# A change to a kernel

A Trainium2 kernel in raw Bass. Each change is traced through the code before it is run; then its result is given, and at the end why.

## The inputs

From the reference program:

~~~python
kernel_name = 'mk_prb_d1_jaxref_r4_89203e'
_drawn_inputs = setup_inputs
def setup_inputs(seed: int=0):
    np.random.seed(seed)
    _w = jnp.asarray
    def _L0_attn_setup():
        import jax, jax.numpy as jnp
        import numpy as np
        B, T, D, P, ALPHA, PR = (4, 1024, 256, 128, 4, 64)
        key = jax.random.key(seed)
        ks = jax.random.split(key, 9)
        g = lambda k, shape, scale: jax.random.normal(k, shape, jnp.float32) * scale
        return {'x': jax.random.normal(ks[0], (B, T, D), jnp.float32), 'W_toP': g(ks[1], (D, P), D ** (-0.5)), 'W_U': g(ks[2], (D, P, ALPHA), D ** (-0.5)), 'W_F': g(ks[3], (D, P), D ** (-0.5)), 'W_V': g(ks[4], (P, ALPHA), 1.0), 'W_lam': g(ks[5], (P, PR), P ** (-0.5)), 'B_mat': g(ks[6], (P, PR), P ** (-0.5)), 'C_mat': g(ks[7], (PR, P), PR ** (-0.5)), 'W_fromP': g(ks[8], (P, D), P ** (-0.5))}
    _L0_attn_in = _L0_attn_setup()
    def _L0_ffn_setup():
        import jax, jax.numpy as jnp
        import numpy as np
        def _bitlinear(x, w_latent):
            scale = jax.lax.stop_gradient(jnp.clip(jnp.mean(jnp.abs(w_latent), axis=1, keepdims=True), 1e-05, None))
            tern = jnp.clip(jnp.round(w_latent / scale), -1.0, 1.0)
            w = w_latent + jax.lax.stop_gradient(tern - w_latent)
            return x @ (w * scale).T
        key = jax.random.key(seed)
        ks = jax.random.split(key, 6)
        dim, hidden, rank = (256, 1024, 16)
        B, S = (4, 1024)
        x = jax.random.normal(ks[0], (B, S, dim), dtype=jnp.float32)
        w_fc = 0.02 * jax.random.normal(ks[1], (hidden, dim), dtype=jnp.float32)
        w_proj = 0.02 * jax.random.normal(ks[2], (dim, hidden), dtype=jnp.float32)
        u = 0.02 * jax.random.normal(ks[3], (hidden, rank), dtype=jnp.float32)
        v = 0.02 * jax.random.normal(ks[4], (rank, dim), dtype=jnp.float32)
        fast_b = jax.random.normal(ks[5], (rank, rank), dtype=jnp.float32)
        gate = jnp.float32(0.05)
        return {'x': x, 'fast_b': fast_b, 'w_fc': w_fc, 'w_proj': w_proj, 'u': u, 'v': v, 'gate': gate}
    _L0_ffn_in = _L0_ffn_setup()
    _d = {'L0_attn_x': _L0_attn_in['x'], 'L0_attn_W_toP': _L0_attn_in['W_toP'], 'L0_attn_W_U': _L0_attn_in['W_U'], 'L0_attn_W_F': _L0_attn_in['W_F'], 'L0_attn_W_V': _L0_attn_in['W_V'], 'L0_attn_W_lam': _L0_attn_in['W_lam'], 'L0_attn_B_mat': _L0_attn_in['B_mat'], 'L0_attn_C_mat': _L0_attn_in['C_mat'], 'L0_attn_W_fromP': _L0_attn_in['W_fromP'], 'L0_ffn_fast_b': _L0_ffn_in['fast_b'], 'L0_ffn_w_fc': _L0_ffn_in['w_fc'], 'L0_ffn_w_proj': _L0_ffn_in['w_proj'], 'L0_ffn_u': _L0_ffn_in['u'], 'L0_ffn_v': _L0_ffn_in['v'], 'L0_ffn_gate': _L0_ffn_in['gate']}
    _x0 = _d['L0_attn_x']
    _d['L0_attn_x'] = jax.random.normal(jax.random.fold_in(jax.random.key(seed), 1), (16, 1024, 256), dtype=_x0.dtype)
    del _x0
    return _d
def setup_inputs(seed=0):
    import zlib
    import numpy as np
    out = dict(_drawn_inputs(seed))
    spreads = {}
    factors = {'L0_ffn_fast_b': 8.0,
     'L0_ffn_w_fc': 6.575,
     'L0_ffn_w_proj': 5.217,
     'L0_ffn_u': 8.0,
     'L0_ffn_v': 8.0,
     'L0_attn_W_F': 8.0,
     'L0_attn_W_lam': 3.539}
    for name, (base, spread) in spreads.items():
        noise = np.random.default_rng([zlib.crc32(name.encode()), seed]).standard_normal(out[name].shape)
        drawn = base * np.exp(spread * noise) if base else spread * noise
        out[name] = jnp.asarray(drawn.astype(out[name].dtype))
    for name, factor in factors.items():
        out[name] = (out[name] * factor).astype(out[name].dtype)
    return out
~~~

## The kernel

This version passes the check below. Parts that the changes do not touch are left out, as marked.

~~~python
from contextlib import ExitStack
import concourse.bass as bass
from concourse import mybir
F32 = mybir.dt.float32
F32R = mybir.dt.float32r
I32 = mybir.dt.int32
ALU = mybir.AluOpType
ACT = mybir.ActivationFunctionType
AX = mybir.AxisListType
P = 128
TOK = 512
CH = TOK // P
# ... lines 13 to 19 left out
def at(tile, per, more):
    value = tile * per + more
    return max(value, 0) if isinstance(value, int) else value
def ring_dma(tile, slot, ring):
    return at(tile, 16 // ring, 16 - slot * 16 // ring)
def build(nc, x, W_toP, W_U, W_F, W_V, W_lam, B_mat, C_mat, W_fromP, fast_b, w_fc, w_proj, u, v, gate, out):
    NB, T, D = x.shape
    HID = w_fc.shape[0]
    PR = W_lam.shape[1]
    R = fast_b.shape[0]
    AL = W_V.shape[1]
    NT = NB * T // TOK
    TPS = T // TOK
    KD = D // P
    H = HID // P
# ... lines 35 to 37 left out
    with ExitStack() as ctx:
        def sb(name, shape, dt=F32):
            return ctx.enter_context(nc.sbuf_tensor(name, shape, dt))
        def sem(name):
            return ctx.enter_context(nc.semaphore(name))
        wfc_nat = sb("wfc_nat", [P, H, D])
        wpj_nat = sb("wpj_nat", [P, KD, HID])
# ... lines 45 to 47 left out
        wf_nat = sb("wf_nat", [P, KD, P])
        wlam_nat = sb("wlam_nat", [P, PR])
        b_nat = sb("b_nat", [P, PR])
        cc_nat = sb("cc_nat", [P, P])
        wfrom_nat = sb("wfrom_nat", [P, D])
        fb_nat = sb("fb_nat", [R, R])
        u_nat = sb("u_nat", [P, H, R])
# ... lines 55 to 60 stand in the diff
        wt_h = sb("wt_h", [P, KD, P], F32R)
        wt_l = sb("wt_l", [P, KD, P], F32R)
        wf_h = sb("wf_h", [P, KD, P], F32R)
        wf_l = sb("wf_l", [P, KD, P], F32R)
        uz_h = sb("uz_h", [P, KD, P], F32R)
        uz_l = sb("uz_l", [P, KD, P], F32R)
        wlam_h = sb("wlam_h", [P, PR], F32R)
        wlam_l = sb("wlam_l", [P, PR], F32R)
        cc_h = sb("cc_h", [P, P], F32R)
        cc_l = sb("cc_l", [P, P], F32R)
        wfrom_h = sb("wfrom_h", [P, D], F32R)
        wfrom_l = sb("wfrom_l", [P, D], F32R)
        s1 = sb("s1", [P, H])
        s2 = sb("s2", [P, KD])
        s1_half = sb("s1_half", [P, H])
        s1_neg = sb("s1_neg", [P, H])
        s2_half = sb("s2_half", [P, KD])
        s2_neg = sb("s2_neg", [P, KD])
# ... lines 79 to 86 stand in the diff
        wfromT = sb("wfromT", [P, KD, P])
        uT = sb("uT", [R, HID])
        low_nat = sb("low_nat", [P, H, R])
        low_hr = sb("low_hr", [P, H, R], F32R)
        low_rep = sb("low_rep", [P, H, P])
        xbuf = sb("xbuf", [P, UNROLL, CH, D])
        stats = sb("stats", [P, CH, 6])
        mean = sb("mean", [P, CH])
        m_dif = sb("m_dif", [P, CH])
        var_eps = sb("var_eps", [P, CH])
        var_half = sb("var_half", [P, CH])
        c_half, c_quarter, c_minus_half, c_three_half, c_count, c_eps = (
            sb(f"c_{n}", [P, CH]) for n in ("half", "quarter", "minus_half", "three_half", "count", "eps"))
# ... lines 100 to 115 left out
        q_h = sb("q_h", [P, QR, TOK], F32R)
        q_l = sb("q_l", [P, QR, TOK], F32R)
        yT = sb("yT", [P, KD, TOK])
        obuf = sb("obuf", [P, 2, CH, D])
        bank = [ctx.enter_context(nc.psum_tensor(f"bank{n}", [P, TOK], F32)) for n in range(8)]
        p_bank = bank[0:2]
        y_bank = bank[2:4]
        m_bank = bank[4:8]
        w_loaded = {n: sem(f"w_loaded_{n}") for n in ("fc", "proj", "top", "u", "small")}
        x_loaded = [sem(f"x_loaded{n}") for n in range(UNROLL)]
# ... lines 126 to 139 stand in the diff
        pool_steps = sem("pool_steps")
        rstd_done = sem("rstd_done")
        xn_done = sem("xn_done")
        xT_ready = sem("xT_ready")
        xTh_done = sem("xTh_done")
        xTl_done = sem("xTl_done")
# ... lines 146 to 158 left out
        th_done = sem("th_done")
        tl_done = sem("tl_done")
        p_ready = sem("p_ready")
        r_done = sem("r_done")
        q_done = sem("q_done")
# ... lines 164 to 173 stand in the diff
                tile_steps(i, i)
            with eng.Fori(1, NT // UNROLL - 1) as turn:
                for k in range(UNROLL):
                    tile_steps(turn * UNROLL + k, k)
            for k in range(UNROLL):
                tile_steps(NT - UNROLL + k, k)
        def is_tile(i, n):
            return isinstance(i, int) and i == n
        @block.sync
        def _(sp):
            sp.dma_start(xbuf[:, 0, :, :], x_t[0]).then_inc(x_loaded[0], 16)
            sp.dma_start(wfc_nat[:, :, :], w_fc.rearrange("(h p) d -> p h d", p=P)).then_inc(w_loaded["fc"], 16)
            sp.dma_start(wpj_nat[:, :, :], w_proj.rearrange("(g p) h -> p g h", p=P)).then_inc(w_loaded["proj"], 16)
# ... lines 187 to 201 left out
            sp.wait_ge(added, 2 * NT)
            sp.dma_start(out_t[NT - 1], obuf[:, (NT - 1) % 2, :, :]).then_inc(stored[(NT - 1) % 2], 16)
            for n in range(2):
                sp.wait_ge(stored[n], 16 * NT // 2)
        @block.gpsimd
        def _(pool):
            pool.memset(ident[:, :], 0.0).then_inc(ident_ready, 1)
            pool.wait_ge(ident_ready, 1)
            pool.affine_select(out=ident[:, :], in_=ident[:, :], compare_op=ALU.not_equal, fill=1.0,
                               base=0, pattern=[[-1, P]], channel_multiplier=1).then_inc(ident_ready, 1)
            for tile, value in ((c_half, 0.5), (c_quarter, 0.25), (c_minus_half, -0.5), (c_three_half, 1.5),
# ... lines 213 to 219 stand in the diff
                steps = [0]
                def link(ins):
                    steps[0] += 1
                    ins.then_inc(pool_steps, 1)
                    pool.wait_ge(pool_steps, at(i, POOL_STEPS, steps[0]))
                tt = pool.tensor_tensor
                pool.wait_ge(bn_done, at(i, CH, CH))
                pool.wait_ge(xn_done, at(i, CH, 0))
                tt(mean[:, :], stats[:, :, 1], stats[:, :, 4], ALU.add)
                tt(m_dif[:, :], stats[:, :, 1], stats[:, :, 4], ALU.subtract)
# ... lines 230 to 236 left out
                tt(var_half[:, :], var_eps[:, :], c_minus_half[:, :], ALU.mult).then_inc(var_done, 1)
                pool.wait_ge(guess_done, at(i, 1, 1))
                for n in range(NEWTON):
                    link(tt(newton[:, :], rstd[:, :], rstd[:, :], ALU.mult))
                    link(tt(newton[:, :], newton[:, :], var_half[:, :], ALU.mult))
                    link(tt(newton[:, :], newton[:, :], c_three_half[:, :], ALU.add))
                    ins = tt(rstd[:, :], rstd[:, :], newton[:, :], ALU.mult)
                    if n < NEWTON - 1:
                        link(ins)
                    else:
                        ins.then_inc(rstd_done, 1)
                assert steps[0] == POOL_STEPS
            def fg_low(i):
# ... lines 250 to 258 stand in the diff
                if not is_tile(i, NT - 1):
                    fg_low(i + 1)
            run_tiles(pool, tile_steps)
        @block.scalar
        def _(act):
            act.dma_start(wtop_nat[:, :, :], W_toP.rearrange("(k p) n -> p k n", p=P)).then_inc(w_loaded["top"], 16)
            act.dma_start(wu_nat[:, :, :], W_U.rearrange("(k p) n a -> p k (n a)", p=P)).then_inc(w_loaded["u"], 16)
            act.dma_start(wv_all[:, :], W_V.rearrange("n a -> (n a)").rearrange("(o m) -> o m", o=1)
                          .broadcast_to([P, P * AL])).then_inc(w_loaded["small"], 16)
            act.dma_start(wf_nat[:, :, :], W_F.rearrange("(k p) n -> p k n", p=P)).then_inc(w_loaded["small"], 16)
            act.dma_start(wlam_nat[:, :], W_lam).then_inc(w_loaded["small"], 16)
            act.dma_start(b_nat[:, :], B_mat).then_inc(w_loaded["small"], 16)
            act.dma_start(cc_nat[0:PR, :], C_mat).then_inc(w_loaded["small"], 16)
            act.dma_start(cc_nat[PR:P, :], C_mat).then_inc(w_loaded["small"], 16)
            act.dma_start(wfrom_nat[:, :], W_fromP).then_inc(w_loaded["small"], 16)
            act.dma_start(fb_nat[:, :], fast_b).then_inc(w_loaded["small"], 16)
            act.dma_start(u_nat[:, :, :], u.rearrange("(h p) r -> p h r", p=P)).then_inc(w_loaded["small"], 16)
            act.dma_start(v_nat[:, :], v).then_inc(w_loaded["small"], 16)
            act.dma_start(gate_all[:, :], gate.broadcast_to([P, 1])).then_inc(w_loaded["small"], 16)
            def t_high(i):
                act.wait_ge(t_ready, at(i, 1, 1))
                act.wait_ge(q_used, at(i, H, 1 - H))
                act.activation(t_h[:, :], m_bank[1][:, :], ACT.Copy).then_inc(th_done, 1)
            def xT_high(i, k):
                for half in range(KD):
                    act.wait_ge(xT_ready, at(i, KD, half + 1))
                    act.wait_ge(p_ready, at(i, H, -H))
                    act.activation(xT_h[:, k % 2, half, :], m_bank[half][:, :], ACT.Copy).then_inc(xTh_done, 1)
# ... lines 287 to 292 left out
            def z_high(i, k):
                act.wait_ge(uz_ready, at(i, 1, 1))
                act.wait_ge(p_ready, at(i, H, -H))
                act.activation(z_st[PR:P, k % 2, :], m_bank[0][PR:P, :], ACT.Copy).then_inc(zh_done, 1)
            def decay(i):
                act.wait_ge(laml_ready, at(i, 1, 1))
                act.wait_ge(scan_done, at(i, 1, 0))
                act.activation(lam[:, :], m_bank[2][0:PR, :], ACT.Sigmoid).then_inc(lam_done, 1)
            def relu(i, h):
                act.wait_ge(p_ready, at(i, H, h + 1))
                act.wait_ge(q_done, at(i, H, h - 1))
                act.activation(r_buf[:, h % 2, :], p_bank[h % 2][:, :], ACT.Relu,
                               scale=s1[:, h:h + 1]).then_inc(r_done, 1)
            def square(i, h):
                act.wait_ge(r_done, at(i, H, h + 1))
                act.wait_ge(ql_done, at(i, H, h + 1 - QR))
                act.activation(q_buf[:, h % QR, :], r_buf[:, h % 2, :], ACT.Square).then_inc(q_done, 1)
# ... lines 310 to 339 stand in the diff
            run_tiles(act, tile_steps)
            y_scaled(NT - 1)
        @block.vector
        def _(dve):
            links = [0]
            def link(ins):
                links[0] += 1
                ins.then_inc(prep_dve, 1)
                dve.wait_ge(prep_dve, links[0])
# ... lines 349 to 353 left out
            def guess(i):
                dve.wait_ge(var_done, at(i, 1, 1))
                dve.tensor_scalar(rstd[:, :].bitcast(I32), var_eps[:, :].bitcast(I32), -0.5, RSQRT_BITS,
                                  ALU.mult, ALU.add).then_inc(guess_done, 1)
            def norm(i, k, chunks):
                dve.wait_ge(rstd_done, at(i, 1, 1))
                dve.wait_ge(xT_ready, at(i, KD, 0))
                for c in chunks:
                    dve.tensor_scalar(xn[:, c, :], xbuf[:, k % UNROLL, c, :], mean[:, c:c + 1],
                                      rstd[:, c:c + 1], ALU.subtract, ALU.mult).then_inc(xn_done, 1)
            def xT_low(i, k):
                for half in range(KD):
                    dve.wait_ge(xTh_done, at(i, KD, half + 1))
                    dve.tensor_tensor(xT_l[:, k % 2, half, :], m_bank[half][:, :], xT_h[:, k % 2, half, :],
                                      ALU.subtract).then_inc(xTl_done, 1)
            def z_low(i, k):
                dve.wait_ge(zh_done, at(i, 1, 1))
                rows = slice(PR + 2 * R, P)
                dve.tensor_tensor(z_st[rows, k % 2, :], m_bank[0][rows, :], z_st[rows, k % 2, :],
                                  ALU.subtract).then_inc(zl_done, 1)
            def t_low(i):
                dve.wait_ge(th_done, at(i, 1, 1))
                dve.tensor_tensor(t_l[:, :], m_bank[1][:, :], t_h[:, :], ALU.subtract).then_inc(tl_done, 1)
            def scan(i, k):
                dve.wait_ge(uz_ready, at(i, 1, 1))
                dve.wait_ge(lam_done, at(i, 1, 1))
                before = 0.0
                if k % TPS:
                    before = s_seq[:, (k - 1) % 2, TOK - 1:TOK]
                dve.tensor_tensor_scan(s_seq[:, k % 2, :], lam[:, :], m_bank[0][0:PR, :], before,
                                       ALU.mult, ALU.add).then_inc(scan_done, 1)
                dve.wait_ge(scan_done, at(i, 1, 1))
                dve.wait_ge(t_ready, at(i, 1, 0))
                dve.tensor_copy(s_st[0:PR, :], s_seq[:, k % 2, :]).then_inc(sh_done, 1)
                dve.wait_ge(sh_done, at(i, 1, 1))
                dve.tensor_tensor(s_st[PR:P, :], s_seq[:, k % 2, :], s_st[0:PR, :],
                                  ALU.subtract).then_inc(sl_done, 1)
            def split_q(i, h):
                dve.wait_ge(q_done, at(i, H, h + 1))
                dve.wait_ge(q_used, at(i, H, h + 1 - QR))
                dve.tensor_copy(q_h[:, h % QR, :], q_buf[:, h % QR, :]).then_inc(qh_done, 1)
                dve.wait_ge(qh_done, at(i, H, h + 1))
                dve.tensor_tensor(q_l[:, h % QR, :], q_buf[:, h % QR, :], q_h[:, h % QR, :],
                                  ALU.subtract).then_inc(ql_done, 1)
            def add_residual(i, k):
                dve.wait_ge(stored[k % 2], at(i, 8, 16 - 8 * (k % 2) - 16))
                for j in range(2):
                    dve.wait_ge(oT_ready, at(i, 2, j + 1))
                    cs = slice(2 * j, 2 * j + 2)
# ... lines 403 to 434 stand in the diff
            for kd in range(KD):
                ins = dve.tensor_tensor(wu_nat[:, kd, :], wu_nat[:, kd, :], wv_all[:, :], ALU.mult)
            link(ins)
            link(dve.tensor_reduce(wt_nat[:, :, :], wu_nat[:, :, :].rearrange("p k (n a) -> p (k n) a", a=AL),
# ... lines 439 to 487 stand in the diff
                if n % 2 == 0:
                    ins = dve.tensor_copy(low_rep[:, :, cols], low_hr[:, :, :])
# ... lines 490 to 526 stand in the diff
                    if h == 6 and not last:
                        scan(i + 1, k + 1)
                    if h == 7 and two_more:
# ... lines 530 to 535 stand in the diff
            def split3(dst, parts, start, stop):
                n = 0
                for wh, wl, mh, ml in parts:
                    for w, m in ((wh, mh), (wh, ml), (wl, mh)):
                        ins = pe.matmul(dst, w, m, start=start and n == 0, stop=stop and n == 3 * len(parts) - 1)
                        n += 1
                return ins
            def turn_x(i):
                pe.wait_ge(xn_done, at(i, CH, CH))
                for half in range(KD):
                    if half == 0:
                        pe.wait_ge(scan_done, at(i, 1, 0))
                        pe.wait_ge(zl_done, at(i, 1, 0))
                    else:
                        pe.wait_ge(tl_done, at(i, 1, 0))
                    for c in range(CH):
                        ins = pe.transpose(m_bank[half][:, c * P:(c + 1) * P], xn[:, c, half * P:(half + 1) * P],
                                           ident[:, :])
                    ins.then_inc(xT_ready, 1)
# ... lines 555 to 557 left out
            def gate_product(i, k):
                pe.wait_ge(xTl_done, at(i, KD, KD))
                pe.wait_ge(lam_done, at(i, 1, 0))
                split3(m_bank[2][:, :], xparts(wf_h, wf_l, k), True, True).then_inc(f_ready, 1)
            def uz_product(i, k):
                pe.wait_ge(xTl_done, at(i, KD, KD))
                split3(m_bank[0][:, :], xparts(uz_h, uz_l, k), True, True).then_inc(uz_ready, 1)
            def decay_product(i):
                pe.wait_ge(fgl_done, at(i, 1, 1))
                split3(m_bank[2][0:PR, :], [(wlam_h[:, :], wlam_l[:, :], fg_h[:, :], fg_l[:, :])],
                       True, True).then_inc(laml_ready, 1)
            def t_product(i, k):
                pe.wait_ge(xTl_done, at(i, KD, KD))
                pe.wait_ge(added, at(i, 2, -3))
                split3(m_bank[1][:, :], xparts(wt_h, wt_l, k), True, False)
            def c_product(i):
                pe.wait_ge(sl_done, at(i, 1, 1))
                pe.matmul(m_bank[1][:, :], cc_h[:, :], s_st[:, :], start=False, stop=False)
# ... lines 576 to 583 stand in the diff
                pe.wait_ge(r_done, at(i, H, h - 1))
                if h == 0:
                    pe.wait_ge(zl_done, at(i, 1, 1))
                dst = p_bank[h % 2][:, :]
                cols = slice(h * P, (h + 1) * P)
                for kd in range(KD):
                    for m in (xT_h, xT_l):
                        pe.matmul(dst, tern1[:, kd, cols], m[:, k % 2, kd, :], start=(kd == 0 and m is xT_h), stop=False)
                pe.matmul(dst, low_st[:, cols], z_st[:, k % 2, :], start=False, stop=True).then_inc(p_ready, 1)
            def project(i, h):
                pe.wait_ge(ql_done, at(i, H, h + 1))
                for g in range(KD):
                    for m in (q_h, q_l):
                        ins = pe.matmul(y_bank[g][:, :], tern2[:, h, g * P:(g + 1) * P], m[:, h % QR, :],
# ... lines 598 to 604 stand in the diff
                    else:
                        pe.wait_ge(added, at(i, 2, 0))
                    for n in range(2):
                        c = 2 * j + n
                        for g in range(KD):
# ... lines 610 to 697 stand in the diff
                        if h == 6:
                            t_product(i + 1, k + 1)
                        if h == 7:
                            c_product(i + 1)
# ... lines 702 to 732 left out
~~~

## The check

Each version is built for the chip and then run in the instruction-level simulator with its race detector on. The run must end, and the outputs must be finite and agree with the reference within bounds. A version can fail by a data race, a semaphore race, a deadlock, NaN or inf, wrong values, a read of memory that it has not written, or a refusal by the build. The simulator fills memory that was never written with NaN and refuses most reads of bytes that still belong to an earlier tile. The race detector takes semaphore waits and drains, with what follows from them, as order. Queue order serves between TensorE's matmuls and transposes, except in the row-tile case below; on another engine it does not order a compute instruction's write after an earlier compute instruction's read, whatever the distance. It also counts as data races, when nothing orders them, two engines on one PSUM bank and 32-partition quadrant, reads included; two matmuls from different row tiles of one tiling mode into one bank and quadrant; and two Pool instructions in which different Q7 cores both read or both write the same 16 partitions, the cores being counted from each operand's start partition. A wait on an engine's compute instruction covers its earlier compute instructions. Most reads of SBUF or PSUM bytes last written under another tensor's name are refused, padding included.

## Change 1, to the kernel above

~~~diff
--- before.py
+++ after.py
@@ -55,6 +55,8 @@
         v_nat = sb("v_nat", [R, D])
         gate_all = sb("gate_all", [P, 1])
         ident = sb("ident", [P, P])
+        ident_r = sb("ident_r", [P, P], F32R)
+        minus_r = sb("minus_r", [P, P], F32R)
         tern1 = sb("tern1", [P, KD, HID], F32R)
         tern2 = sb("tern2", [P, H, D], F32R)
         low_st = sb("low_st", [P, HID], F32R)
@@ -79,8 +81,11 @@
         s2_inv = sb("s2_inv", [P, KD])
         s1_inv = sb("s1_inv", [P, H])
         gate_s1 = sb("gate_s1", [P, H])
-        t1_nat = sb("t1_nat", [P, H, D])
-        t2_nat = sb("t2_nat", [P, KD, HID])
+        over1 = sb("over1", [P, H, D], F32R)
+        under1 = sb("under1", [P, H, D], F32R)
+        over2 = sb("over2", [P, KD, HID], F32R)
+        under2 = sb("under2", [P, KD, HID], F32R)
+        abs_out = sb("abs_out", [P, HID])
         wt_nat = sb("wt_nat", [P, KD, P])
         wtT = sb("wtT", [P, D])
         uz_nat = sb("uz_nat", [P, KD, P])
@@ -126,14 +131,25 @@
         stored = [sem(f"stored{n}") for n in range(2)]
         ident_ready = sem("ident_ready")
         zeros_ready = sem("zeros_ready")
+        ident_r_ready = sem("ident_r_ready")
+        abs1_done = sem("abs1_done")
+        abs2_done = sem("abs2_done")
+        s2_ready = sem("s2_ready")
+        split_hi = sem("split_hi")
+        split_lo = sem("split_lo")
+        uz_h_done = sem("uz_h_done")
+        wfrom_h_done = sem("wfrom_h_done")
+        low_h_done = sem("low_h_done")
         prep_pe = sem("prep_pe")
-        prep_out = sem("prep_out")
+        prep_act = sem("prep_act")
+        prep_vec = sem("prep_vec")
         prep_dve = sem("prep_dve")
         t1_ready = sem("t1_ready")
         t2_ready = sem("t2_ready")
         wt_ready = sem("wt_ready")
         low_ready = sem("low_ready")
-        weights_ready = sem("weights_ready")
+        wt_split = sem("wt_split")
+        uz_split = sem("uz_split")
         bn_done = sem("bn_done")
         var_done = sem("var_done")
         guess_done = sem("guess_done")
@@ -164,10 +180,24 @@
         qh_done = sem("qh_done")
         ql_done = sem("ql_done")
         q_used = sem("q_used")
-        y_done = sem("y_done")
+        y0_done = sem("y0_done")
+        y1_done = sem("y1_done")
         oT_ready = sem("oT_ready")
         added = sem("added")
-        PREP_BANKS = 17
+        prep_banks = [bank[n] for n in (0, 1, 2, 3, 7)]
+        readers = ["act",
+                   "vec",
+                   "act",
+                   "act", "act",
+                   "vec",
+                   "vec",
+                   "vec"] + ["act"] * 10
+        LOW_STEP, T1_STEP, LST_STEP, T2_STEP = 6, 8, 12, 14
+        def prep_bank(step):
+            return prep_banks[step % len(prep_banks)]
+        def wait_read(eng, step):
+            who = readers[step]
+            eng.wait_ge(prep_act if who == "act" else prep_vec, readers[:step + 1].count(who))
         block = ctx.enter_context(nc.Block())
         def run_tiles(eng, tile_steps):
             for i in range(UNROLL):
@@ -213,7 +243,6 @@
                                 (c_count, 1.0 / D), (c_eps, EPS)):
                 ins = pool.memset(tile[:, :], value)
             ins.then_inc(ident_ready, 1)
-            pool.wait_ge(ident_ready, 3)
             pool.memset(low_rep[:, :, 0:PR], 0.0).then_inc(zeros_ready, 1)
             pool.memset(z_st[0:PR, :, :].bitcast(F32), 0.0).then_inc(zeros_ready, 1)
             def moments_of(i):
@@ -250,9 +279,13 @@
                 pool.wait_ge(fgh_done, at(i, 1, 1))
                 pool.wait_ge(laml_ready, at(i, 1, 0))
                 pool.tensor_tensor(fg_l[:, :], fg[:, :], fg_h[:, :], ALU.subtract).then_inc(fgl_done, 1)
+            pool.wait_ge(ident_ready, 3)
             moments_of(0)
+            pool.wait_ge(split_hi, 3)
+            for lo, hi, of in ((wf_l, wf_h, wf_nat), (wlam_l, wlam_h, wlam_nat), (cc_l, cc_h, cc_nat)):
+                pool.tensor_tensor(lo[:], of[:], hi[:], ALU.subtract).then_inc(split_lo, 1)
+            fg_low(0)
             moments_of(1)
-            fg_low(0)
             def tile_steps(i, k):
                 if not (isinstance(i, int) and i + 2 >= NT):
                     moments_of(i + 2)
@@ -310,30 +343,75 @@
             def y_scaled(i):
                 act.wait_ge(q_used, at(i, H, H))
                 act.wait_ge(oT_ready, at(i, 2, 0))
-                for half in range(KD):
-                    act.activation(yT[:, half, :], y_bank[half][:, :], ACT.Copy,
-                                   scale=s2[:, half:half + 1]).then_inc(y_done, 1)
+                act.activation(yT[:, 0, :], y_bank[0][:, :], ACT.Copy, scale=s2[:, 0:1]).then_inc(y0_done, 1)
+            act.wait_ge(w_loaded["fc"], 16)
+            for h in range(H):
+                if h:
+                    act.wait_ge(abs1_done, h)
+                act.activation(abs_out[:, 0:D], wfc_nat[:, h, :], ACT.Abs, accum_out=s1[:, h:h + 1]).then_inc(abs1_done, 1)
+            act.wait_ge(w_loaded["small"], 16 * 11)
+            for hi, of in ((wf_h, wf_nat), (wlam_h, wlam_nat), (cc_h, cc_nat)):
+                act.activation(hi[:], of[:], ACT.Copy).then_inc(split_hi, 1)
+            act.wait_ge(w_loaded["proj"], 16)
+            act.wait_ge(abs1_done, H)
+            for g in range(KD):
+                if g:
+                    act.wait_ge(abs2_done, g)
+                act.activation(abs_out[:, :], wpj_nat[:, g, :], ACT.Abs, accum_out=s2[:, g:g + 1]).then_inc(abs2_done, 1)
+            act.wait_ge(ident_ready, 3)
+            act.activation(ident_r[:, :], ident[:, :], ACT.Copy)
+            act.activation(minus_r[:, :], ident[:, :], ACT.Copy, scale=-1.0).then_inc(ident_r_ready, 1)
+            def written(step):
+                act.wait_ge(prep_pe, step + 1)
+                return prep_bank(step)
+            b = written(0)
+            act.activation(uz_nat[:, :, PR:P], b[:, 0:KD * 4 * R].rearrange("p (k n) -> p k n", k=KD),
+                           ACT.Copy).then_inc(prep_act, 1)
+            b = written(2)
+            act.wait_ge(s2_ready, 1)
+            for g in range(KD):
+                ins = act.activation(wfromT[:, g, :], b[:, g * P:(g + 1) * P], ACT.Copy, scale=s2_inv[:, g:g + 1])
+            ins.then_inc(prep_act, 1)
+            for n in range(2):
+                b = written(3 + n)
+                act.activation(uT[:, n * TOK:(n + 1) * TOK], b[0:R, :], ACT.Copy).then_inc(prep_act, 1)
+            wait_read(act, 5)
+            wait_read(act, 0)
+            act.activation(uz_h[:, :, :], uz_nat[:, :, :], ACT.Copy).then_inc(uz_h_done, 1)
+            wait_read(act, LOW_STEP)
+            act.activation(low_hr[:, :, :], low_nat[:, :, :], ACT.Copy).then_inc(low_h_done, 1)
+            b = written(7)
+            act.activation(wfrom_h[:, :], b[:, 0:D], ACT.Copy).then_inc(wfrom_h_done, 1)
             xT_high(0, 0)
-            act.wait_ge(weights_ready, 1)
             gates(0)
             z_high(0, 0)
+            for n in range(4):
+                b = written(T1_STEP + n)
+                act.activation(tern1[:, n // 2, (n % 2) * TOK:(n % 2 + 1) * TOK], b[:, :], ACT.Copy).then_inc(prep_act, 1)
             decay(0)
+            for n in range(2):
+                b = written(LST_STEP + n)
+                act.activation(low_st[:, n * TOK:(n + 1) * TOK], b[:, :], ACT.Copy).then_inc(prep_act, 1)
+            for n in range(4):
+                b = written(T2_STEP + n)
+                act.activation(tern2[:, 2 * n:2 * n + 2, :], b[:, :].rearrange("p (h o) -> p h o", h=2),
+                               ACT.Copy).then_inc(prep_act, 1)
             def tile_steps(i, k):
                 last = is_tile(i, NT - 1)
                 for h in range(H):
                     if h == 0:
                         t_high(i)
-                    relu(i, h)
-                    if h == 1 and not last:
-                        xT_high(i + 1, k + 1)
                     if h == 2 and not is_tile(i, 0):
                         y_scaled(i - 1)
+                    relu(i, h)
                     square(i, h)
                     if last:
                         continue
-                    if h == 2:
+                    if h == 1:
+                        xT_high(i + 1, k + 1)
+                    if h == 3:
                         gates(i + 1)
-                    if h == 3:
+                    if h == 4:
                         z_high(i + 1, k + 1)
                     if h == 5:
                         decay(i + 1)
@@ -403,32 +481,11 @@
                     dve.tensor_tensor(obuf[:, k % 2, cs, :],
                                       m_bank[1 + 2 * j][:, :].rearrange("p (c d) -> p c d", c=2),
                                       xbuf[:, k % UNROLL, cs, :], ALU.add).then_inc(added, 1)
+            def y_scaled(i):
+                dve.wait_ge(q_used, at(i, H, H))
+                dve.wait_ge(oT_ready, at(i, 2, 0))
+                dve.tensor_scalar(yT[:, 1, :], y_bank[1][:, :], s2[:, 1:2], None, ALU.mult).then_inc(y1_done, 1)
             moments(0, 0)
-            guess(0)
-            norm(0, 0, range(CH))
-            dve.wait_ge(w_loaded["fc"], 16)
-            link(dve.tensor_reduce(s1[:, :], wfc_nat[:, :, :], AX.X, ALU.add, apply_absolute_value=True))
-            link(dve.tensor_scalar(s1[:, :], s1[:, :], 1.0 / D, 1e-5, ALU.mult, ALU.max))
-            dve.tensor_scalar(s1_half[:, :], s1[:, :], 0.5, None, ALU.mult)
-            link(dve.tensor_scalar(s1_neg[:, :], s1[:, :], -0.5, None, ALU.mult))
-            for h in range(H):
-                ins = dve.tensor_scalar(t1_nat[:, h, :], wfc_nat[:, h, :], s1_neg[:, h:h + 1], None, ALU.is_lt)
-            link(ins)
-            for h in range(H):
-                dve.scalar_tensor_tensor(out=t1_nat[:, h, :], in0=wfc_nat[:, h, :], scalar=s1_half[:, h:h + 1],
-                                         in1=t1_nat[:, h, :], op0=ALU.is_gt, op1=ALU.subtract).then_inc(t1_ready, 1)
-            dve.wait_ge(w_loaded["proj"], 16)
-            link(dve.tensor_reduce(s2[:, :], wpj_nat[:, :, :], AX.X, ALU.add, apply_absolute_value=True))
-            link(dve.tensor_scalar(s2[:, :], s2[:, :], 1.0 / HID, 1e-5, ALU.mult, ALU.max))
-            dve.tensor_scalar(s2_half[:, :], s2[:, :], 0.5, None, ALU.mult)
-            dve.reciprocal(s2_inv[:, :], s2[:, :])
-            link(dve.tensor_scalar(s2_neg[:, :], s2[:, :], -0.5, None, ALU.mult))
-            for g in range(KD):
-                ins = dve.tensor_scalar(t2_nat[:, g, :], wpj_nat[:, g, :], s2_neg[:, g:g + 1], None, ALU.is_lt)
-            link(ins)
-            for g in range(KD):
-                dve.scalar_tensor_tensor(out=t2_nat[:, g, :], in0=wpj_nat[:, g, :], scalar=s2_half[:, g:g + 1],
-                                         in1=t2_nat[:, g, :], op0=ALU.is_gt, op1=ALU.subtract).then_inc(t2_ready, 1)
             dve.wait_ge(w_loaded["top"], 16)
             dve.wait_ge(w_loaded["u"], 16)
             dve.wait_ge(w_loaded["small"], 16 * 11)
@@ -439,49 +496,41 @@
                                    AX.X, ALU.add))
             dve.tensor_tensor(wt_nat[:, :, :], wt_nat[:, :, :], wtop_nat[:, :, :], ALU.add).then_inc(wt_ready, 1)
             dve.wait_ge(wt_ready, 1)
-            for hi, of in ((wt_h, wt_nat), (wf_h, wf_nat), (wlam_h, wlam_nat), (cc_h, cc_nat)):
-                ins = dve.tensor_copy(hi[:], of[:])
-            link(ins)
-            for lo, hi, of in ((wt_l, wt_h, wt_nat), (wf_l, wf_h, wf_nat), (wlam_l, wlam_h, wlam_nat),
-                               (cc_l, cc_h, cc_nat)):
-                ins = dve.tensor_tensor(lo[:], of[:], hi[:], ALU.subtract)
-            link(ins)
-            link(dve.reciprocal(s1_inv[:, :], s1[:, :]))
+            link(dve.tensor_copy(wt_h[:, :, :], wt_nat[:, :, :]))
+            dve.tensor_tensor(wt_l[:, :, :], wt_nat[:, :, :], wt_h[:, :, :], ALU.subtract).then_inc(wt_split, 1)
+            guess(0)
+            def scales(s, half, neg, inv, count, summed):
+                dve.wait_ge(*summed)
+                link(dve.tensor_scalar(s[:, :], s[:, :], 1.0 / count, 1e-5, ALU.mult, ALU.max))
+                dve.tensor_scalar(half[:, :], s[:, :], 0.5, None, ALU.mult)
+                dve.reciprocal(inv[:, :], s[:, :])
+                link(dve.tensor_scalar(neg[:, :], s[:, :], -0.5, None, ALU.mult))
+            scales(s1, s1_half, s1_neg, s1_inv, D, (abs1_done, H))
             link(dve.tensor_scalar(gate_s1[:, :], s1_inv[:, :], gate_all[:, 0:1], None, ALU.mult))
+            norm(0, 0, range(CH))
+            for h in range(H):
+                dve.tensor_scalar(over1[:, h, :], wfc_nat[:, h, :], s1_half[:, h:h + 1], None, ALU.is_gt)
+                dve.tensor_scalar(under1[:, h, :], wfc_nat[:, h, :], s1_neg[:, h:h + 1], None, ALU.is_lt
+                                  ).then_inc(t1_ready, 1)
+                if h == 3:
+                    scales(s2, s2_half, s2_neg, s2_inv, HID, (abs2_done, KD))
+                    dve.tensor_scalar(s2_neg[:, :], s2_neg[:, :], 1.0, None, ALU.mult).then_inc(s2_ready, 1)
+            def written(step):
+                dve.wait_ge(prep_pe, step + 1)
+                return prep_bank(step)
+            b = written(1)
+            dve.tensor_copy(wtT[:, :], b[:, 0:D]).then_inc(prep_vec, 1)
+            b = written(5)
+            dve.tensor_copy(uz_nat[:, :, 0:PR], b[:, 0:KD * PR].rearrange("p (k n) -> p k n", k=KD)
+                            ).then_inc(prep_vec, 1)
+            b = written(LOW_STEP)
+            dve.tensor_tensor(low_nat[:, :, :], b[:, 0:H * R].rearrange("p (h r) -> p h r", h=H),
+                              gate_s1[:, :].rearrange("p (h o) -> p h o", o=1).broadcast_to([P, H, R]),
+                              ALU.mult).then_inc(prep_vec, 1)
+            dve.wait_ge(uz_h_done, 1)
+            dve.tensor_tensor(uz_l[:, :, :], uz_nat[:, :, :], uz_h[:, :, :], ALU.subtract).then_inc(uz_split, 1)
             xT_low(0, 0)
-            outs = [0]
-            def read_out():
-                outs[0] += 1
-                dve.wait_ge(prep_pe, outs[0])
-                return bank[(outs[0] - 1) % 8]
-            vb = read_out()
-            for kd in range(KD):
-                for n in range(4):
-                    ins = dve.tensor_copy(uz_nat[:, kd, PR + n * R:PR + (n + 1) * R], vb[:, kd * R:(kd + 1) * R])
-            ins.then_inc(prep_out, 1)
-            b = read_out()
-            dve.tensor_copy(wtT[:, :], b[:, 0:D]).then_inc(prep_out, 1)
-            b = read_out()
-            for g in range(KD):
-                ins = dve.tensor_scalar(wfromT[:, g, :], b[:, g * P:(g + 1) * P], s2_inv[:, g:g + 1], None, ALU.mult)
-            ins.then_inc(prep_out, 1)
-            for n in range(2):
-                b = read_out()
-                dve.tensor_copy(uT[:, n * TOK:(n + 1) * TOK], b[0:R, :]).then_inc(prep_out, 1)
-            b = read_out()
-            link(dve.tensor_copy(uz_nat[:, :, 0:PR], b[:, 0:KD * PR].rearrange("p (k n) -> p k n", k=KD)))
-            dve.tensor_copy(uz_h[:, :, :], uz_nat[:, :, :]).then_inc(prep_out, 1)
-            dve.wait_ge(prep_out, outs[0])
-            link(dve.tensor_tensor(uz_l[:, :, :], uz_nat[:, :, :], uz_h[:, :, :], ALU.subtract))
-            b = read_out()
-            link(dve.tensor_copy(wfrom_h[:, :], b[:, 0:D]))
-            dve.tensor_tensor(wfrom_l[:, :], b[:, 0:D], wfrom_h[:, :], ALU.subtract).then_inc(prep_out, 1)
-            b = read_out()
-            for h in range(H):
-                ins = dve.tensor_scalar(low_nat[:, h, :], b[:, h * R:(h + 1) * R], gate_s1[:, h:h + 1], None, ALU.mult)
-            ins.then_inc(prep_out, 1)
-            dve.wait_ge(prep_out, outs[0])
-            link(dve.tensor_copy(low_hr[:, :, :], low_nat[:, :, :]))
+            dve.wait_ge(low_h_done, 1)
             dve.wait_ge(zeros_ready, 1)
             for n in range(4):
                 cols = slice(PR + n * R, PR + (n + 1) * R)
@@ -490,37 +539,33 @@
                 else:
                     ins = dve.tensor_tensor(low_rep[:, :, cols], low_nat[:, :, :], low_hr[:, :, :], ALU.subtract)
             ins.then_inc(low_ready, 1)
-            for n in range(4):
-                b = read_out()
-                dve.tensor_copy(tern1[:, n // 2, (n % 2) * TOK:(n % 2 + 1) * TOK], b[:, :]).then_inc(prep_out, 1)
-            for n in range(4):
-                b = read_out()
-                dve.tensor_copy(tern2[:, 2 * n:2 * n + 2, :], b[:, :].rearrange("p (h o) -> p h o", h=2)
-                                ).then_inc(prep_out, 1)
-            for n in range(2):
-                b = read_out()
-                if n == 0:
-                    dve.tensor_copy(low_st[:, n * TOK:(n + 1) * TOK], b[:, :]).then_inc(prep_out, 1)
-                else:
-                    dve.tensor_copy(low_st[:, n * TOK:(n + 1) * TOK], b[:, :]).then_inc(weights_ready, 1)
+            b = prep_bank(7)
+            dve.wait_ge(wfrom_h_done, 1)
+            dve.tensor_tensor(wfrom_l[:, :], b[:, 0:D], wfrom_h[:, :], ALU.subtract).then_inc(prep_vec, 1)
+            z_low(0, 0)
+            for g in range(KD):
+                dve.tensor_scalar(over2[:, g, :], wpj_nat[:, g, :], s2_half[:, g:g + 1], None, ALU.is_gt)
+                dve.tensor_scalar(under2[:, g, :], wpj_nat[:, g, :], s2_neg[:, g:g + 1], None, ALU.is_lt
+                                  ).then_inc(t2_ready, 1)
             moments(1, 1)
+            scan(0, 0)
             guess(1)
             norm(1, 1, range(CH))
-            z_low(0, 0)
-            scan(0, 0)
             def tile_steps(i, k):
                 last = is_tile(i, NT - 1)
                 two_more = not (isinstance(i, int) and i + 2 >= NT)
                 for h in range(H):
                     if h == 0:
                         t_low(i)
-                    if h == 1 and not last:
+                    if h == 2 and not is_tile(i, 0):
+                        y_scaled(i - 1)
+                    if h == 2 and not last:
                         xT_low(i + 1, k + 1)
-                    if h == 2 and two_more:
+                    if h == 3 and two_more:
                         moments(i + 2, k + 2)
-                    if h == 3 and two_more:
+                    if h == 4 and two_more:
                         guess(i + 2)
-                    if h == 4 and not last:
+                    if h == 5 and not last:
                         z_low(i + 1, k + 1)
                     if h == 5 and not is_tile(i, 0):
                         add_residual(i - 1, k - 1)
@@ -530,6 +575,7 @@
                         norm(i + 2, k + 2, range(CH))
                     split_q(i, h)
             run_tiles(dve, tile_steps)
+            y_scaled(NT - 1)
             add_residual(NT - 1, NT - 1)
         @block.tensor
         def _(pe):
@@ -576,8 +622,8 @@
                 pe.matmul(m_bank[1][:, :], cc_l[:, :], s_st[:, :], start=False, stop=True).then_inc(t_ready, 1)
             def from_product(i):
                 pe.wait_ge(tl_done, at(i, 1, 1))
-                pe.wait_ge(y_done, at(i, KD, 0))
                 for g in range(KD):
+                    pe.wait_ge((y0_done, y1_done)[g], at(i, 1, 0))
                     split3(y_bank[g][:, :], [(wfrom_h[:, g * P:(g + 1) * P], wfrom_l[:, g * P:(g + 1) * P],
                                               t_h[:, :], t_l[:, :])], True, False)
             def hidden(i, k, h):
@@ -598,7 +644,8 @@
                                         start=False, stop=(h == H - 1 and m is q_l))
                 ins.then_inc(q_used, 1)
             def turn_y(i):
-                pe.wait_ge(y_done, at(i, KD, KD))
+                pe.wait_ge(y0_done, at(i, 1, 1))
+                pe.wait_ge(y1_done, at(i, 1, 1))
                 for j in range(2):
                     if j == 0:
                         pe.wait_ge(tl_done, at(i, 1, 1))
@@ -610,88 +657,93 @@
                             ins = pe.transpose(m_bank[1 + 2 * j][:, n * D + g * P:n * D + (g + 1) * P],
                                                yT[:, g, c * P:(c + 1) * P], ident[:, :])
                     ins.then_inc(oT_ready, 1)
+            def claim(step):
+                if step >= len(prep_banks):
+                    wait_read(pe, step - len(prep_banks))
+                return prep_bank(step)
+            def turn_ternary(step, blocks):
+                b = claim(step)
+                for m, (over, under) in enumerate(blocks):
+                    dst = b[:, m * P:(m + 1) * P]
+                    pe.matmul(dst, over, ident_r[:, :], start=True, stop=False)
+                    ins = pe.matmul(dst, under, minus_r[:, :], start=False, stop=True)
+                ins.then_inc(prep_pe, 1)
             pe.wait_ge(ident_ready, 2)
-            turn_x(0)
-            pe.wait_ge(xTl_done, KD)
-            outs = [0]
-            def prep_bank():
-                outs[0] += 1
-                if outs[0] > 8:
-                    pe.wait_ge(prep_out, outs[0] - 8)
-                return bank[(outs[0] - 1) % 8]
             pe.wait_ge(w_loaded["small"], 16 * 11)
-            b = prep_bank()
+            b = claim(0)
             for kd in range(KD):
-                ins = pe.transpose(b[:, kd * R:(kd + 1) * R], v_nat[:, kd * P:(kd + 1) * P], ident[0:R, 0:R])
+                for n in range(4):
+                    ins = pe.transpose(b[:, (4 * kd + n) * R:(4 * kd + n + 1) * R], v_nat[:, kd * P:(kd + 1) * P],
+                                       ident[0:R, 0:R])
             ins.then_inc(prep_pe, 1)
             pe.wait_ge(wt_ready, 1)
-            b = prep_bank()
+            b = claim(1)
             for kd in range(KD):
                 ins = pe.transpose(b[:, kd * P:(kd + 1) * P], wt_nat[:, kd, :], ident[:, :])
             ins.then_inc(prep_pe, 1)
-            b = prep_bank()
+            b = claim(2)
             for g in range(KD):
                 ins = pe.transpose(b[:, g * P:(g + 1) * P], wfrom_nat[:, g * P:(g + 1) * P], ident[:, :])
             ins.then_inc(prep_pe, 1)
             for n in range(2):
-                b = prep_bank()
+                b = claim(3 + n)
                 for m in range(4):
                     ins = pe.transpose(b[0:R, m * P:(m + 1) * P], u_nat[:, 4 * n + m, :], ident[:, :])
                 ins.then_inc(prep_pe, 1)
-            b = prep_bank()
-            pe.wait_ge(prep_out, 2)
+            b = claim(5)
+            wait_read(pe, 1)
             for kd in range(KD):
                 ins = pe.matmul(b[:, kd * PR:(kd + 1) * PR], wtT[:, kd * P:(kd + 1) * P], b_nat[:, :],
                                 start=True, stop=True)
             ins.then_inc(prep_pe, 1)
-            b = prep_bank()
-            pe.wait_ge(prep_out, 3)
-            for g in range(KD):
-                ins = pe.transpose(b[:, g * P:(g + 1) * P], wfromT[:, g, :], ident[:, :])
-            ins.then_inc(prep_pe, 1)
-            b = prep_bank()
-            pe.wait_ge(prep_out, 5)
+            b = claim(LOW_STEP)
+            wait_read(pe, 4)
             for h in range(H):
                 ins = pe.matmul(b[:, h * R:(h + 1) * R], uT[:, h * P:(h + 1) * P], fb_nat[:, :],
                                 start=True, stop=True)
             ins.then_inc(prep_pe, 1)
-            pe.wait_ge(t1_ready, H)
+            b = claim(7)
+            wait_read(pe, 2)
+            for g in range(KD):
+                ins = pe.transpose(b[:, g * P:(g + 1) * P], wfromT[:, g, :], ident[:, :])
+            ins.then_inc(prep_pe, 1)
+            turn_x(0)
+            pe.wait_ge(split_lo, 3)
+            gate_product(0, 0)
+            pe.wait_ge(uz_split, 1)
+            uz_product(0, 0)
+            pe.wait_ge(ident_r_ready, 1)
             for n in range(4):
-                b = prep_bank()
+                pe.wait_ge(t1_ready, 4 * (n % 2) + 4)
+                turn_ternary(T1_STEP + n, [tuple(t[:, 4 * (n % 2) + m, (n // 2) * P:(n // 2 + 1) * P]
+                                                 for t in (over1, under1)) for m in range(4)])
+            decay_product(0)
+            pe.wait_ge(low_ready, 1)
+            for n in range(2):
+                b = claim(LST_STEP + n)
                 for m in range(4):
-                    ins = pe.transpose(b[:, m * P:(m + 1) * P],
-                                       t1_nat[:, 4 * (n % 2) + m, (n // 2) * P:(n // 2 + 1) * P], ident[:, :])
+                    ins = pe.transpose(b[:, m * P:(m + 1) * P], low_rep[:, 4 * n + m, :], ident[:, :])
                 ins.then_inc(prep_pe, 1)
             pe.wait_ge(t2_ready, KD)
             for n in range(4):
-                b = prep_bank()
-                for m in range(4):
-                    h, g = 2 * n + m // 2, m % 2
-                    ins = pe.transpose(b[:, m * P:(m + 1) * P], t2_nat[:, g, h * P:(h + 1) * P], ident[:, :])
-                ins.then_inc(prep_pe, 1)
-            pe.wait_ge(low_ready, 1)
-            for n in range(2):
-                b = prep_bank()
-                for m in range(4):
-                    ins = pe.transpose(b[:, m * P:(m + 1) * P], low_rep[:, 4 * n + m, :], ident[:, :])
-                ins.then_inc(prep_pe, 1)
-            pe.wait_ge(weights_ready, 1)
-            pe.wait_ge(zeros_ready, 2)
-            gate_product(0, 0)
-            uz_product(0, 0)
-            decay_product(0)
+                turn_ternary(T2_STEP + n, [tuple(t[:, m % 2, (2 * n + m // 2) * P:(2 * n + m // 2 + 1) * P]
+                                                 for t in (over2, under2)) for m in range(4)])
+            pe.wait_ge(wt_split, 1)
             t_product(0, 0)
             c_product(0)
+            pe.wait_ge(zeros_ready, 2)
+            for step in range(len(readers) - len(prep_banks), len(readers)):
+                wait_read(pe, step)
             def tile_steps(i, k):
                 first, last = is_tile(i, 0), is_tile(i, NT - 1)
                 for h in range(H):
                     hidden(i, k, h)
                     if not last:
-                        if h == 0:
+                        if h == 1:
                             turn_x(i + 1)
-                        if h == 2:
+                        if h == 3:
                             gate_product(i + 1, k + 1)
-                        if h == 3:
+                        if h == 4:
                             uz_product(i + 1, k + 1)
                         if h == 5:
                             decay_product(i + 1)
~~~

### Trace

1. Diff in order.
- SBUF: adds `ident_r`, `minus_r`, four F32R masks (`over1`, `under1`, `over2`, `under2`) and `abs_out`; drops `t1_nat`, `t2_nat`.
- Semaphores: `prep_out` splits into `prep_act`/`prep_vec`, `weights_ready` goes, several are new, and `y_done` becomes `y0_done`/`y1_done`.
- Prep uses five banks (0, 1, 2, 3, 7) with a `readers` list of 18 steps.
- Pool: `ident_ready` wait moved; Pool makes `wf_l`, `wlam_l`, `cc_l`; `fg_low(0)` precedes `moments_of(1)`.
- ACT: Abs sums into `s1`/`s2`, splits, identities, bank reads; the loop order shifts.
- DVE: prep is reordered, and it scales `yT[:, 1]`.
- PE: ternary blocks by two matmuls, new prep order, loop stages `turn_x`, `gate_product` and `uz_product` one h later.

2. Space. Growth is 1 KiB for the identities, 32 − 16 KiB for the masks and 4 KiB for `abs_out`: 21 KiB. `QR`, `UNROLL` and some shapes are in left-out lines, so no exact total forms. Printed sizes plus the tiles implied by use, with four x slots, give about 194 KiB for `QR` 2 and about 206 KiB for `QR` 4, against about 208 usable in the Trainium skill's SBUF page. No printed line puts it over.

3. Can the reader counts name the wrong read? ACT increments `prep_act` for steps 0, 2, 3, 4, then 8 to 17: values 1 to 14. DVE increments `prep_vec` for 1, 5, 6, 7: values 1 to 4. `readers` gives 4 for step 7, which is `wfrom_l`; ACT's earlier read of that bank is covered because DVE waits `wfrom_h_done`. Each semaphore has one incrementing engine, so no other increment can meet a wait.

4. Bank reuse. Step 5 takes bank 0 after `wait_read(0)`; step 7 takes bank 2 after step 2; step 9 takes bank 7 after step 4; step 12 takes bank 2 after `prep_vec` ≥ 4; step 17 takes bank 2 after step 12. Interleaved tile-0 work uses banks 4, 5, 6 only, disjoint. Before the loop PE waits for reads of 13 to 17, covering banks 3, 7, 0, 1, 2, hence also `tern1`, `low_st`, `tern2`.

5. Does prep deadlock? DVE: `guess(0)` needs Pool's `moments_of(0)`, which needs only bn and constants. `scales(s1)` needs `abs1_done` 8, early on ACT. At h = 3 it needs `abs2_done` 2, also ahead of ACT's wait on `s2_ready`. PE reaches step 4 without ACT reads; step 5 needs `prep_act` 1 and `prep_vec` 1, both reachable. ACT then waits `prep_vec` 2 and 3, and reads step 7. DVE waits `uz_h_done`, then sits in `xT_low`; PE does `turn_x(0)` right after step 7 and ACT does `xT_high` after `wfrom_h`. `gate_product(0)` needs `split_lo` 3: Pool had `split_hi` 3 early. `uz_split` precedes `xT_low` on DVE. No cycle.

6. Second half. `z_low(0)` needs ACT's `z_high`, before the tern1 reads. PE steps 8 to 11 need reads 3 to 6, all done. `decay_product(0)` needs `fgl_done` 1, and Pool now runs `fg_low(0)` before `moments_of(1)`; that order matters, since DVE reaches `guess(1)` only after `scan(0)`. Step 12 needs `prep_vec` 4, issued before `z_low`. Steps 14 to 17 need `t2_ready` 2, before `scan`. `c_product(0)` needs `sl_done`. It closes.

7. Same-engine hazards. `s2_neg` is rewritten in place with `s2_ready`, without a link, and `under2` reads it on DVE. Is that read ordered? ACT waits `s2_ready`, writes `wfromT`, increments `prep_act` to 2; PE step 7 waits for that; ACT's `wfrom_h` waits for step 7; DVE waits `wfrom_h_done` before `under2`. Ordered. `s1_half`, `s1_neg`, `s1_inv` are covered by the link on the last. `abs_out` rewrites each wait on the preceding count, and the proj pass waits `abs1_done` 8. ACT reads `uz_nat` after `wait_read(5)` and `wait_read(0)`.

8. Removed waits. Pool's `ident_ready` 3 now stands before `moments_of(0)`, the first constant reader; the zero memsets touch other tiles. Small loads: 11 DMAs make 176, as waited by ACT, and Pool inherits that through `split_hi`. `rstd` is overwritten by `guess(1)` after `norm(0)`: `var_done` 2 follows Pool's wait for `xn_done` 4. `s2` for ACT's `y_scaled` follows `s2_ready`.

9. Ternary values. `over.T @ I + under.T @ (-I)` equals the former difference transposed. `start=True` for block m clears the bank's bits, but block m−1 is already finished, and the second matmul finds its own bits set. `t1_ready` 4 covers h 0 to 3, and 8 the rest. The T2 indices (m % 2, 2n + m//2) match the removed ones. `uz_nat` gets columns in (kd, n) order, eight blocks of 16. Abs sums over 256 and 1024 feed the same mean and clamp.

10. Loop, middle tile i = 5. `turn_x(6)` at h 1 waits `scan_done` 6, `zl_done` 6, `tl_done` 6. ACT turns it at h 1, DVE at h 2, PE gates at h 3 waiting `xTl_done` 14. `z_high` at 4 follows `uz_product` at 4; `z_low` at 5, `decay` at 5, `scan` at 6. Pool needs `guess(7)` from DVE h 4 before `fg_low(6)`, ahead of PE's h 5. `y_scaled(4)` precedes relu 2: `hidden(3)` needs only relu 1, so PE can reach the last project of tile 4 if it is issued by then.

11. `turn_y(4)` writes `m_bank[1]`, which holds xT(6) until `xTl_done`. Its call, and those of `project` and `from_product`, are in left-out lines. If it comes after h 3's gate wait it is ordered; an earlier place at h 2 would race. The printed `add_residual` at h 5 suggests a later place. For halves 0 and 1, `from_product` waits `y0_done`/`y1_done` i, and `turn_y` waits both i + 1. Tail: ACT and DVE each scale tile 31 before `add_residual(31)`.

12. No printed step gives a failure. The riskiest new access is the reuse of bank 2 for step 12 after two engines read step 7; it is closed by `wait_read` at `prep_vec` 4 behind `wfrom_h_done`. The residual doubt is the unseen placement of `turn_y` and the space. The forecast is a pass.

Verdict before the run: it passes the check (chance of passing: 77 in 100).

### Result

The version passed the check.

## Why change 1 passed

A near version deadlocked:

~~~text
DeadlockException: Deadlock detected!
simulate(): machine quiescent with 12 timeline(s) still parked — deadlock:
  Core 0: DVE waits for ACT, ACT waits for PE, PE waits for PL, PL waits for DVE.
  The program has branches, so an instruction said to be still to come may never run.
  Core 0: DVE is stuck at I-2045 (TensorScalarPtr, kernel.py:461): lam_done (Sem149) is 0 and must be >= 1. ACT I-940 (Activation, kernel.py:333) would add 1, but comes 1 instruction after I-939, where ACT is stuck; 11 more instructions would add to it.
[cut]
~~~

From that version to this one:

~~~diff
--- before.py
+++ after.py
@@ -285,6 +285,6 @@
             for lo, hi, of in ((wf_l, wf_h, wf_nat), (wlam_l, wlam_h, wlam_nat), (cc_l, cc_h, cc_nat)):
                 pool.tensor_tensor(lo[:], of[:], hi[:], ALU.subtract).then_inc(split_lo, 1)
+            fg_low(0)
             moments_of(1)
-            fg_low(0)
             def tile_steps(i, k):
                 if not (isinstance(i, int) and i + 2 >= NT):
@@ -548,6 +548,6 @@
                 dve.tensor_scalar(under2[:, g, :], wpj_nat[:, g, :], s2_neg[:, g:g + 1], None, ALU.is_lt
                                   ).then_inc(t2_ready, 1)
+            moments(1, 1)
             scan(0, 0)
-            moments(1, 1)
             guess(1)
             norm(1, 1, range(CH))
~~~

The easiest place to break was the order of tile 0's decay chain and tile 1's moments. In this version DVE issues `scan(0, 0)` before `guess(1)`, while Pool's `moments_of(1)` waits for `guess_done` 2. `scan(0, 0)` needs `lam_done`, ACT's `decay(0)` needs `laml_ready`, PE's `decay_product(0)` needs `fgl_done`, and Pool's `fg_low(0)` supplies that. Because `fg_low(0)` now stands before `moments_of(1)`, the chain finishes first.

The near version had `moments_of(1)` first on Pool and `scan(0, 0)` before `moments(1, 1)` on DVE. The message shows DVE stuck with `lam_done` 0, ACT waiting for PE, PE for Pool and Pool for DVE. The Pool wait is cut off; it is likely `bn_done` in `moments_of(1)`.

Moving `moments(1, 1)` alone would only carry Pool on to `guess_done` 2, still behind `scan(0, 0)`; the Pool swap alone would break the cycle. Both are traced from the code, not run.

The kernel before the change also had `moments_of(1)` before `fg_low(0)`. It was safe because DVE issued `moments(1, 1)`, `guess(1)` and `norm(1, 1, range(CH))` before `scan(0, 0)`. The rule comes from the code: each queue is blocked at its wait, so no cycle of waits may form.

The trace in hindsight. The forecast was right. Step 6 decided it: `fg_low(0)` comes before `moments_of(1)`, and "that order matters, since DVE reaches `guess(1)` only after `scan(0)`". That is the cycle of the near run in its engines, though Pool's wait there was likely `bn_done`. Step 12 put the main risk in the reuse of bank 2, which is indeed closed by `prep_vec` 4, but the near run shows the Pool order as a demonstrated danger.

Step 2 rested on assumed values of `UNROLL` and `QR` and on left-out shapes. Step 11 rested on the left-out calls of `turn_y`, `project` and `from_product`. The pass settles that the build accepts the space and that the simulator finds no race in that placement; it settles nothing about a chip.

To carry over. When a prologue across in-order queues is reordered, follow the current tile's chain through every engine, and check that no queue, before it issues its link of that chain, blocks on a handshake of the next tile that itself waits for that chain.
